# A change to a kernel

A Trainium2 kernel in raw Bass. Each change is traced through the code before it is run; then its result is given, and at the end why.

## The inputs

From the reference program:

~~~python
kernel_name = 'mk_sandwich_d1_jaxref_r4_e9ebc0'
_drawn_inputs = setup_inputs
def setup_inputs(seed: int=0):
    np.random.seed(seed)
    _w = jnp.asarray
    def _L0_attn_setup():
        import jax, jax.numpy as jnp
        import numpy as np
        B, S, HIDDEN = (2, 512, 1024)
        TP = 2
        PART = HIDDEN // TP
        NUM_HEADS = 16 // TP
        HEAD_DIM = PART // NUM_HEADS
        MASKED_BIAS = -10000.0
        key = jax.random.key(seed)
        k_x, k_wq, k_bq, k_wo, k_bo = jax.random.split(key, 5)
        x = jax.random.normal(k_x, (B, S, HIDDEN), dtype=jnp.float32)
        w_qkv = jax.random.normal(k_wq, (3 * PART, HIDDEN), dtype=jnp.float32) * 0.02
        b_qkv = jax.random.normal(k_bq, (3 * PART,), dtype=jnp.float32) * 0.02
        w_o = jax.random.normal(k_wo, (HIDDEN, PART), dtype=jnp.float32) * 0.02
        b_o = jax.random.normal(k_bo, (HIDDEN,), dtype=jnp.float32) * 0.02
        return {'x': x, 'w_qkv': w_qkv, 'b_qkv': b_qkv, 'w_o': w_o, 'b_o': b_o}
    _L0_attn_in = _L0_attn_setup()
    def _L0_ffn_setup():
        import jax, jax.numpy as jnp
        import numpy as np
        RANKS = (8, 16, 32, 64)
        TOPK = 1
        SCALING = 1.0 / 4
        key = jax.random.key(seed)
        ks = jax.random.split(key, 7)
        D_IN, D_OUT, MAX_R, N_RANKS = (1024, 1024, 64, len(RANKS))
        B_, S_ = (4, 512)
        return {'hidden_states': jax.random.normal(ks[0], (B_, S_, D_IN), jnp.float32), 'W': jax.random.normal(ks[1], (D_OUT, D_IN), jnp.float32) * 0.02, 'b': jax.random.normal(ks[2], (D_OUT,), jnp.float32) * 0.02, 'A': jax.random.normal(ks[3], (MAX_R, D_IN), jnp.float32) * 0.02, 'B': jnp.zeros((D_OUT, MAX_R), jnp.float32) + jax.random.normal(ks[4], (D_OUT, MAX_R), jnp.float32) * 0.02, 'gate_w': jax.random.normal(ks[5], (N_RANKS, D_IN), jnp.float32) * 0.02, 'gate_b': jax.random.normal(ks[6], (N_RANKS,), jnp.float32) * 0.02}
    _L0_ffn_in = _L0_ffn_setup()
    _d = {'L0_attn_x': _L0_attn_in['x'], 'L0_attn_w_qkv': _L0_attn_in['w_qkv'], 'L0_attn_b_qkv': _L0_attn_in['b_qkv'], 'L0_attn_w_o': _L0_attn_in['w_o'], 'L0_attn_b_o': _L0_attn_in['b_o'], 'L0_ffn_W': _L0_ffn_in['W'], 'L0_ffn_b': _L0_ffn_in['b'], 'L0_ffn_A': _L0_ffn_in['A'], 'L0_ffn_B': _L0_ffn_in['B'], 'L0_ffn_gate_w': _L0_ffn_in['gate_w'], 'L0_ffn_gate_b': _L0_ffn_in['gate_b']}
    _x0 = _d['L0_attn_x']
    _d['L0_attn_x'] = jax.random.normal(jax.random.fold_in(jax.random.key(seed), 1), (8, 512, 1024), dtype=_x0.dtype)
    del _x0
    return _d
def setup_inputs(seed=0):
    import zlib
    import numpy as np
    out = dict(_drawn_inputs(seed))
    spreads = {}
    factors = {'L0_ffn_b': 3.238, 'L0_ffn_gate_b': 22.242}
    for name, (base, spread) in spreads.items():
        noise = np.random.default_rng([zlib.crc32(name.encode()), seed]).standard_normal(out[name].shape)
        drawn = base * np.exp(spread * noise) if base else spread * noise
        out[name] = jnp.asarray(drawn.astype(out[name].dtype))
    for name, factor in factors.items():
        out[name] = (out[name] * factor).astype(out[name].dtype)
    return out
~~~

## The kernel

This version passes the check below. Parts that the changes do not touch are left out, as marked.

~~~python
from collections import namedtuple
from contextlib import ExitStack
import concourse.bass as bass
from concourse import mybir
ALU = mybir.AluOpType
ACT = mybir.ActivationFunctionType
AX = mybir.AxisListType
F32 = mybir.dt.float32
F32R = mybir.dt.float32r
U32 = mybir.dt.uint32
P = 128
EPS = 1e-5
MASKED = -10000.0
Programs = namedtuple("Programs", "sync gpsimd vector scalar tensor last_transposes last_values last_low", defaults=(None,) * 3)
class Constants:
    def __init__(self, nc, ctx, NG, S):
        def sb(name, shape, dt):
            return ctx.enter_context(nc.sbuf_tensor(name, shape, dt))
# ... lines 19 to 23 left out
        self.vt = sb("vt", [P, S], F32)
class Output:
    AHEAD = 4
    def __init__(self, nc, ctx, whole, S, D, PART, R, NAG):
        def sb(name, shape, dt, c=ctx):
            return c.enter_context(nc.sbuf_tensor(name, shape, dt))
        def sem(name):
            return whole.enter_context(nc.semaphore(name))
        KD, KV = D // P, PART // P
        self.R, self.KV = R, KV
        self.woh = sb("woh", [P, KV, D], F32R)
        with ExitStack() as early:
            wo_raw = sb("wo_raw", [P, KV, D], F32, early)
        self.wol = sb("wol", [P, KV, D], F32R)
        self.vraw = sb("vraw", [P, 2, KV, P], F32)
        self.vh = sb("vh", [P, 2, KV, P], F32R)
        self.vl = sb("vl", [P, 2, KV, P], F32R)
        self.wagh = sb("wagh", [P, KD, NAG], F32R)
        self.bo_s = sb("bo_s", [P, D], F32)
        with ExitStack() as early:
            wag_raw = sb("wag_raw", [P, KD, NAG], F32, early)
            B_raw = sb("B_raw", [P, D], F32, early)
        self.wagl = sb("wagl", [P, KD, NAG], F32R)
        self.Bl = sb("Bl", [P, D], F32R)
        self.Bh = sb("Bh", [P, D], F32R)
        self.y = [sb(f"y{i}", [P, D], F32) for i in range(3)]
# ... lines 50 to 57 stand in the diff
        self.x2n = sb("x2n", [P, D], F32)
        self.floats = 2 * KV * D + 6 * PART + 2 * KD * (2 * PART + S) + 6 * D
        self.stats = [small[:, 12 * c:12 * c + 12] for c in range(3)]
        row = [[36 + 5 * i + j for j in range(5)] for i in range(6)]
        self.mv = [small[:, r[0]:r[0] + 2] for r in row]
        self.var_eps = [small[:, r[2]:r[2] + 1] for r in row]
        self.rstd = [small[:, r[3]:r[3] + 1] for r in row]
        self.shift = [small[:, r[4]:r[4] + 1] for r in row]
# ... lines 66 to 74 left out
        self.v_landed = [sem(f"v_landed{i}") for i in range(2)]
        self.x_landed = [sem(f"xt_landed{i}") for i in range(2)]
        self.v_hi = sem("v_hi")
        self.v_ready = sem("v_ready")
        self.o_full = sem("o_full")
        self.y_done = sem("y_done")
        self.mv_ready = [sem(f"mv_ready{i}") for i in range(3)]
        self.ln_ready = [sem(f"ln_ready{i}") for i in range(3)]
        self.z_done = sem("z_done")
        self.x1_done = sem("x1_done")
# ... lines 85 to 87 left out
        self.x2_lo = sem("x2_lo")
        self.zf_done = sem("zf_done")
# ... lines 90 to 95 stand in the diff
        .rearrange("b p k t -> (b p) k t")
def attention_phase(nc, whole, x, wqkvT, bqk, bv, valsT, wl_late, vals_stored, ps_o, C, W, woT, bo, wagT, BT, gb):
    NB, S, D = x.shape
    E = wqkvT.shape[1]
    PART = E // 3
    HD = 64
    NH = PART // HD
    NPAIR = NH // 2
    KD = D // P
    NT = S // P
# ... lines 106 to 110 left out
    S_OFF = {3: 0, 2: 512, 0: 896, 1: 1024}
# ... lines 112 to 138 left out
    AHEAD = (1, 2, 3, 6, 7)
# ... lines 140 to 142 left out
    with ExitStack() as ctx:
        def sb(name, shape, dt, c=ctx):
            return c.enter_context(nc.sbuf_tensor(name, shape, dt))
        def sem(name):
            return whole.enter_context(nc.semaphore(name))
# ... lines 148 to 152 left out
        xs = sb("xs", [P, 3, D], F32)
# ... lines 154 to 175 left out
        stats = sb("stats", [P, NT, 12], F32)
        mv = sb("mv", [P, NT, 2], F32)
# ... lines 178 to 193 left out
        ps_t = [ctx.enter_context(nc.psum_tensor(f"ps_t{i}", [P, 512], F32)) for i in range(2)]
        ps_v = ctx.enter_context(nc.psum_tensor("ps_v", [P, 512], F32))
        x_landed = [sem(f"x_landed{i}") for i in range(NT)]
# ... lines 197 to 202 left out
        mv_ready = sem("mv_ready")
# ... lines 204 to 238 left out
        held = sem("held")
# ... lines 240 to 261 left out
        xf = x.rearrange("b s d -> (b s) d")
        vf = valsT.rearrange("b c t -> (b c) t")
        ident, mhalf, eps, vt = C.ident, C.mhalf, C.eps, C.vt
# ... lines 265 to 334 left out
            def body(b):
                sp.wait_ge(k_full, 4 * b + 1)
                for t in range(3):
                    load_x(t, b + 1)
                for h in range(SLOTS):
                    if h == 2:
                        sp.wait_ge(v_full, 4 * b + 4)
                        load_x(3, b + 1)
                    if h == 9:
                        dup_k(1, b + 1)
                    if h == 7:
                        dup_k(0, b + 1)
                        store_vals(h - 2, b)
                    if h < NH:
                        move_p(h, b)
                    if h in (2, 4):
                        dup_k(h // 2 + 1, b)
                    if 2 <= h < 6 or h > 7:
                        store_vals(h - 2, b)
                    if h == 6:
                        store_vals(h - 2, b)
                        sp.wait_ge(k_full, 4 * b + 5)
                        sp.dma_start(wl_v_late[:, :, :].bitcast(F32), wl_late[:, :, :]).then_inc(wl_back, 16)
# ... lines 358 to 422 left out
        def gpsimd(pool):
# ... lines 424 to 455 left out
            def normalise(h, b):
                q = h % 2
                pool.drain()
                for i in reversed(range(NT)):
                    at = pr[:, q, S_OFF[i]:S_OFF[i] + (i + 1) * P]
# ... lines 461 to 477 left out
            def body(b):
                for h in range(NH):
                    if h == X_SLOT:
                        split_x(0, b + 1, (0, 1))
                        split_x(1, b + 1, (2, 3))
                    denominator(h, b)
                    weights(h, b)
                    normalise(h, b)
                    if h == X_SLOT:
                        split_x(1, b + 1, (1,))
                    if h < 4:
                        layernorm(h, b + 1)
                    diagonal(h, b)
            def next_low(n):
                _, _, raw_place, hi, lo = W.chunks[n]
                pool.wait_ge(next_hi, n + 1)
                pool.tensor_tensor(lo, raw_place, hi.bitcast(F32), ALU.subtract).then_inc(next_lo_pool, 1)
            def tile_scale(c, row, n):
                pool.wait_ge(W.mv_ready[c], n + 1)
                pool.tensor_tensor(W.var_eps[row], W.mv[row][:, 1:2], eps[:, :], ALU.add)
                pool.drain()
                pool.tensor_tensor(W.rstd[row], W.var_eps[row], mhalf[:, :], ALU.pow)
                pool.drain()
                pool.tensor_scalar(W.shift[row], W.mv[row][:, 0:1], W.rstd[row], -1.0, ALU.mult, ALU.mult)\
                    .then_inc(W.ln_ready[c], 1)
            def tile_residual(n):
                pool.wait_ge(W.x_landed[0], 16 * (n + 1))
                for half in range(2):
                    pool.wait_ge(W.z_done, 2 + 2 * n + half + 1)
                    cols = slice(PART * half, PART * half + PART)
# ... lines 508 to 514 stand in the diff
                    if h >= 5:
                        if h == 6:
                            tile_scale(0, 0, 0)
# ... lines 518 to 563 left out
        def vector(dve):
# ... lines 565 to 626 left out
            def scores_mask(h, b):
                H = 8 * b + h
# ... lines 629 to 649 left out
            def vals_sum(h, b):
                H = 8 * b + h
# ... lines 652 to 869 left out
        def scalar(act):
# ... lines 871 to 934 left out
            def vals_lo_part(h, b):
                H = 8 * b + h
# ... lines 937 to 1127 left out
        def values(pe, h, b):
            H = 8 * b + h
# ... lines 1130 to 1139 left out
        def value_totals_spread(pe, h, b):
            H = 8 * b + h
# ... lines 1142 to 1151 left out
        def transpose_p(pe, h, g, b, moved=False):
            H = 8 * b + h
# ... lines 1154 to 1331 left out
            def body(b):
                for h in range(SLOTS):
                    if h < NH and h != BEHIND and h not in AHEAD:
                        scores(h, b)
                    if h == NH + 1:
                        half_step(h, 0, 0, b)
                        transpose_p(pe, NH - 1, 2, b, True)
                        half_step(h, 0, 1, b)
                    else:
                        steps(h, 0, b)
                    if h == BEHIND:
                        scores(h, b, True)
                    if h == 2:
                        value_totals(pe, b)
                    turns(h, 0, b)
                    if h >= 2:
                        values(pe, h - 2, b)
                    if 1 <= h <= NH and h not in (1, BARE, NH):
                        transpose_p(pe, h - 1, 0, b, True)
                        transpose_p(pe, h - 1, 1, b, True)
                    if h == 2:
                        value_totals_spread(pe, 0, b)
                    turns(h, 1, b)
                    if h == 1:
                        half_step(h, 1, 0, b)
                    else:
                        steps(h, 1, b)
                    if h in (1, BARE, NH):
                        transpose_p(pe, h - 1, 0, b, True)
                        transpose_p(pe, h - 1, 1, b, True)
                    if h == 1:
                        half_step(h, 1, 1, b)
                    turns(h, 2, b)
                    if h + 1 in AHEAD:
                        scores(h + 1, b)
                    if 1 <= h < NH:
                        transpose_p(pe, h - 1, 2, b, True)
# ... lines 1369 to 1432 left out
def output_phase(nc, whole, x, valsT, vals_stored, ps_o, C, W, bf, out):
    NB, S, D = x.shape
    PART = valsT.shape[1]
# ... lines 1436 to 1439 left out
    GW = NAG // 3
# ... lines 1441 to 1446 left out
    KV = PART // P
    H = 512
    LAST_PIECES = [(0, H), (H, H + H // 2), (H + H // 2, D)]
    with ExitStack() as ctx:
        def sb(name, shape, dt, c=ctx):
            return c.enter_context(nc.sbuf_tensor(name, shape, dt))
        def sem(name):
# ... lines 1454 to 1464 stand in the diff
        bf_s = sb("bf_s", [P, D], F32)
        gb_s = W.gb_s
# ... lines 1467 to 1470 left out
        um = sb("um", [P, R], F32)
        us = sb("us", [P, 2 * R], F32)
# ... lines 1473 to 1481 stand in the diff
        mv_ready, ln_ready, z_done, x1_done = W.mv_ready, W.ln_ready, W.z_done, W.x1_done
        x2n_ready, x2_full, x2_hi, x2_lo = W.x2n_ready, W.x2_full, W.x2_hi, W.x2_lo
        f_done, zf_done, out_done = W.f_done, W.zf_done, W.out_done
# ... lines 1485 to 1488 left out
        ut_full = sem("ut_full")
        ut_ready = sem("ut_ready")
# ... lines 1491 to 1496 stand in the diff
        def row(c, i):
            return i % 4 if c == 0 else 3 + c
        def sync(sp):
# ... lines 1500 to 1514 stand in the diff
                        sp.dma_start(x2r[:, :].bitcast(F32), x2n[:, :]).then_inc(x2_moved, 16)
                    if i + 1 < left:
                        sp.wait_ge(out_done, 2 + 2 * (4 * b + i + 1))
                        sp.dma_start(outf[bass.ds(b * S + i * P, P), :], x1[i % 4][:, :]).then_inc(out_stored[i % 2], 16)
                        continue
                    for piece, (lo, hi) in enumerate(LAST_PIECES):
                        sp.wait_ge(out_done, 2 + 2 * (4 * b + i) + piece + 1)
                        sp.dma_start(outf[bass.ds(b * S + i * P, P), lo:hi], x1[i % 4][:, lo:hi])\
                            .then_inc(out_stored[i % 2], 16)
# ... lines 1524 to 1530 stand in the diff
            for q in range(2):
                sp.wait_ge(out_stored[q], 16 + 16 * 2 * NB + 16 * (len(LAST_PIECES) - 1) * q)
        def gpsimd(pool):
            def layernorm_scale(c, b, i):
                r = row(c, i)
                pool.wait_ge(mv_ready[c], 4 * b + i + 1)
                pool.tensor_tensor(var_eps[r], mv[r][:, 1:2], eps[:, :], ALU.add)
                pool.drain()
                pool.tensor_tensor(rstd[r], var_eps[r], mhalf[:, :], ALU.pow)
                pool.drain()
                pool.tensor_scalar(shift[r], mv[r][:, 0:1], rstd[r], -1.0, ALU.mult, ALU.mult)\
# ... lines 1542 to 1553 stand in the diff
                    pool.wait_ge(zf_done, 2 + 2 * n + half + 1)
# ... lines 1555 to 1565 stand in the diff
                    if last and i == 3:
                        pool.wait_ge(mv_ready[2], 4 * b + i + 1)
                        pool.tensor_tensor(rstd[row(2, i)], var_eps[row(2, i)], mhalf[:, :], ALU.pow).then_inc(ln_ready[2], 1)
                        continue
                    layernorm_scale(2, b, i)
# ... lines 1571 to 1577 stand in the diff
            def half_statistics(c, t, i):
                dve.bn_stats(stats[c][:, 6 * i:6 * i + 6], t[:, H * i:H * i + H])
            def mean_and_variance(c, i):
                dve.drain()
# ... lines 1582 to 1588 stand in the diff
                                      ALU.add).then_inc(y_done, 1)
                    dve.drain()
                    half_statistics(0, at, half)
                mean_and_variance(0, i)
            def route(n):
                dve.wait_ge(u_full, n + 1)
                dve.tensor_tensor(scores[:, :], ps_f[:, 2, G0:G0 + NG], gb_s[:, :], ALU.add)
                dve.drain()
                pairs = scores[:, :].rearrange("p (a c) -> p c a", c=2)
                dve.tensor_tensor(pmax[:, :], pairs[:, 0, :], pairs[:, 1, :], ALU.max)
                dve.drain()
# ... lines 1600 to 1613 left out
            def second_layernorm(b, i):
                for half in range(2):
                    dve.wait_ge(x1_done, 2 * (4 * b + i) + 2 + half + 1)
                    half_statistics(1, x1[i % 4], half)
                mean_and_variance(1, i)
            def x2_low(b, i):
                for g in range(2):
                    dve.wait_ge(x2_hi, 2 * (4 * b + i) + g + 1)
                    dve.tensor_tensor(x2Tl[i % 2][:, 4 * g:4 * g + 4, :],
                                      ps_x[:, g, :].rearrange("p (k t) -> p k t", k=4),
                                      x2Th[i % 2][:, 4 * g:4 * g + 4, :].bitcast(F32), ALU.subtract).then_inc(x2_lo, 1)
            def v_low(b, i):
# ... lines 1626 to 1631 stand in the diff
                dve.wait_ge(bias_landed, 16)
                for m, g in enumerate(BANK_ORDER):
                    lo, hi = BANK_COLS[g]
                    dve.wait_ge(f_full, 3 * n + m + 1)
                    dve.tensor_tensor(f[:, lo:hi], ps_f[:, g, 0:hi - lo], bf_s[:, lo:hi], ALU.add).then_inc(f_done, 1)
                dve.drain()
# ... lines 1638 to 1656 left out
            def last_out(b, i):
                r = row(2, i)
                dve.bn_aggr(mv[r], bank_stats[:, :])
                dve.drain()
                dve.tensor_scalar(var_eps[r], mv[r][:, 1:2], EPS, None, ALU.add).then_inc(mv_ready[2], 1)
                dve.tensor_scalar(shift[r], mv[r][:, 0:1], -1.0, None, ALU.mult).then_inc(minus_mean, 1)
                dve.wait_ge(ln_ready[2], 4 * b + i + 1)
                for piece, (lo, hi) in enumerate(LAST_PIECES):
                    dve.wait_ge(centred, 1 if hi <= H else 2)
                    dve.scalar_tensor_tensor(out=x1[i][:, lo:hi], in0=f[:, lo:hi], scalar=rstd[r], in1=x1[i][:, lo:hi],
                                             op0=ALU.mult, op1=ALU.add).then_inc(out_done, 1)
            def body(b, last, first=False):
                for i in range(4):
# ... lines 1670 to 1679 stand in the diff
                        second_layernorm(b, i + 2)
                    if not last:
                        x2_low(b, i + 1)
# ... lines 1683 to 1688 stand in the diff
                body(b, False)
            body(NB - 1, True)
            last_out(NB - 1, 3)
        def scalar(act):
            def scaled(out_, in_, r):
                return act.activation(out_, in_, ACT.Identity, scale=rstd[r], bias=shift[r])
            def first_norm(b, i):
# ... lines 1696 to 1704 stand in the diff
                act.wait_ge(ln_ready[1], n + 1)
                for half in range(2):
                    cols = slice(H * half, H * half + H)
                    scaled(x2n[:, cols], x1[i % 4][:, cols], row(1, i)).then_inc(x2n_ready, 1)
            def x2_high(b, i):
                for g in range(2):
                    act.wait_ge(x2_full, 2 + 2 * (4 * b + i) + g + 1)
                    act.activation(x2Th[i % 2][:, 4 * g:4 * g + 4, :], ps_x[:, g, :].rearrange("p (k t) -> p k t", k=4),
                                   ACT.Copy).then_inc(x2_hi, 1)
            def v_high(b, i):
                act.wait_ge(v_landed[i % 2], 16 * (2 * b + i // 2 + 1))
# ... lines 1716 to 1720 left out
            def last_norm(n):
                act.wait_ge(ln_ready[2], n + 1)
                for half in range(2):
                    cols = slice(H * half, H * half + H)
                    scaled(f[:, cols], f[:, cols], row(2, 0)).then_inc(zf_done, 1)
            def last_centre():
                act.wait_ge(minus_mean, 1)
                for half in range(2):
                    cols = slice(H * half, H * half + H)
                    act.activation(f[:, cols], f[:, cols], ACT.Identity, bias=shift[row(2, 0)]).then_inc(centred, 1)
            def body(b, last, first=False):
                for i in range(4):
# ... lines 1733 to 1740 stand in the diff
                    if not last:
                        x2_high(b, i + 1)
                    if not (last and i + 2 > 3):
                        second_norm(b, i + 2)
                    if not (last and i == 3):
# ... lines 1746 to 1751 stand in the diff
                body(b, False)
            body(NB - 1, True)
        def tensor(pe, last_transposes, last_values):
            def attention_product(b, i):
                n = 4 * b + i
                pe.wait_ge(v_ready, n + 1)
                for half in range(2):
                    pe.wait_ge(y_done, 2 * n - 1 + half)
                    cols = slice(H * half, H * half + H)
                    for k in range(KV):
                        for a, w in ((vh, woh), (vh, wol), (vl, woh)):
# ... lines 1763 to 1768 stand in the diff
                        pe.wait_ge(x2n_ready, 2 * n + g + 1)
                        pe.wait_ge(x2_lo, 2 * n - 1 + g)
                        for k in range(4):
                            last = pe.transpose(ps_x[:, g, k * P:(k + 1) * P],
                                                x2n[:, (4 * g + k) * P:(4 * g + k + 1) * P], ident[:, :])
# ... lines 1774 to 1783 left out
            def low_rank(banks):
                for g in banks:
                    lo, hi = BANK_COLS[g]
                    for Bp in (Bh, Bl):
# ... lines 1788 to 1794 stand in the diff
                pe.wait_ge(next_lo_pool, 5)
                for m, g in enumerate(BANK_ORDER):
                    cols = slice(GW * g, GW * g + GW)
                    pe.wait_ge(f_done, 3 * n + m + 1)
                    for k in range(KD):
                        if m == 0 and k in LOW_READY:
                            pe.wait_ge(next_lo, LOW_READY[k])
                        elif m == 0 and k == KD - 1:
                            pe.wait_ge(next_lo_pool, 6)
                        for a, w in ((xh, wagh), (xh, wagl), (xl, wagh)):
                            last = pe.matmul(ps_f[:, g, 0:GW], a[:, k, :], w[:, k, cols],
                                             start=(k == 0 and a is xh and w is wagh), stop=False,
                                             skip_group_check=True)
                        if first and g == 2 and k == 1:
                            last_transposes(pe)
                        if first and g == 2 and k == KD // 2:
# ... lines 1811 to 1816 stand in the diff
                                transpose_x2(n + 1)
                        if g == 1 and k == KD // 2 - 1 and last_tiles:
                            pe.wait_ge(ut_ready, n + 1)
# ... lines 1820 to 1825 stand in the diff
                    low_rank(BANK_ORDER[2:])
                else:
                    pe.wait_ge(ut_ready, n + 1)
                    pe.wait_ge(next_lo, KV + 3)
# ... lines 1830 to 1838 stand in the diff
            body(NB - 1, True)
        return Programs(sync, gpsimd, vector, scalar, tensor)
def build(nc, valsT, wl_late, out, x, wqkvT, bqk, bv, woT, bo, wagT, bf, gb, BT):
    with ExitStack() as whole:
        C = Constants(nc, whole, gb.shape[0], x.shape[1])
        with ExitStack() as room:
            W = Output(nc, room, whole, *x.shape[1:], woT.shape[0], BT.shape[0], wagT.shape[1])
        vals_stored = whole.enter_context(nc.semaphore("vals_stored"))
        ps_o = whole.enter_context(nc.psum_tensor("ps_o", [P, 2, 512], F32))
# ... lines 1848 to 1852 left out
        def _(sp):
# ... lines 1854 to 1856 left out
        def _(pool):
# ... lines 1858 to 1860 left out
        def _(dve):
# ... lines 1862 to 1864 left out
        def _(act):
# ... lines 1866 to 1868 left out
        def _(pe):
            attention.tensor(pe)
            output.tensor(pe, attention.last_transposes, attention.last_values)
def kernel(L0_attn_x, L0_attn_w_qkv, L0_attn_b_qkv, L0_attn_w_o, L0_attn_b_o, L0_ffn_W, L0_ffn_b, L0_ffn_A,
# ... lines 1873 to 1879 left out
    part = b_qkv.shape[0] // 3
# ... lines 1881 to 1895 left out
    valsT = nc.dram_tensor("valsT", (x.shape[0], part, x.shape[1]), F32, kind="Internal").ap()
# ... lines 1897 to 1901 left out
~~~

## The check

Each version is built for the chip and then run in the instruction-level simulator with its race detector on. The run must end, and the outputs must be finite and agree with the reference within bounds. A version can fail by a data race, a semaphore race, a deadlock, NaN or inf, wrong values, a read of memory that it has not written, or a refusal by the build. The simulator fills memory that was never written with NaN and refuses most reads of bytes that still belong to an earlier tile.

## Change 1, to the kernel above

~~~diff
--- before.py
+++ after.py
@@ -50,8 +50,12 @@
         used = 2 * KD * NAG + 2 * D + D + 3 * D
         small = sb("small", [P, 2 * KD * (2 * PART + S) - used - P], F32)
         self.uT = sb("uT", [P, P], F32R)
-        self.z = sb("z", [P, D], F32)
-        self.xs = [sb("xt0", [P, D], F32)]
+        with ExitStack() as early:
+            self.z = sb("z", [P, D], F32, early)
+            self.xs = [sb("xt0", [P, D], F32, early)]
+        self.plane = {(1, 0): sb("plane1h", [P, 2, PART], F32R), (1, 1): sb("plane1l", [P, 2, PART], F32R)}
+        self.spare = small[:, 128:128 + PART]
+        self.stats_2 = small[:, 72:84]
         self.x1 = [sb("x1_0", [P, D], F32), self.y[0]]
         self.x2Th = [sb("x2Th0", [P, KD, P], F32R)]
         self.x2Tl = [sb("x2Tl0", [P, KD, P], F32R)]
@@ -90,6 +94,8 @@
         self.out_done = sem("out_done")
         self.f_done = sem("f_done")
         self.out_stored = [sem(f"out_stored{i}") for i in range(2)]
+        self.m_full = sem("m_full")
+        self.m_out = sem("m_out")
 def vals_tile(valsT, b, i):
     b, i = b + i // 4, i % 4
     return valsT.rearrange("b (k p) t -> b p k t", p=P)[bass.ds(b, 1), :, :, i * P:(i + 1) * P]\
@@ -508,7 +514,7 @@
                     pool.tensor_tensor(W.x1[n][:, cols], W.xs[0][:, cols], W.z[:, cols], ALU.add).then_inc(W.x1_done, 1)
             def last_body(b):
                 turns = ((W.z_done, 2), (W.zf_done, 2), (W.out_done, 2), (W.x2_full, 2), (W.x1_done, 2),
-                         (W.out_stored[0], 16), (W.out_stored[1], 16), (W.f_done, 3))
+                         (W.out_stored[0], 16), (W.out_stored[1], 16), (W.f_done, 3), (W.m_full, 7), (W.m_out, 7))
                 for at, (done, turn) in enumerate(turns):
                     pool.memset(hold[:, 5 + at:6 + at], 0.0).then_inc(done, turn)
                 for h in range(NH):
@@ -1454,11 +1460,12 @@
             return whole.enter_context(nc.semaphore(name))
         sb("weights_room", [P, W.floats], F32)
         wagh, wagl, woh, wol, Bh, Bl = W.wagh, W.wagl, W.woh, W.wol, W.Bh, W.Bl
-        vraw, vh, vl, bo_s, z, x2n = W.vraw, W.vh, W.vl, W.bo_s, W.z, W.x2n
+        vraw, vh, vl, bo_s, x2n = W.vraw, W.vh, W.vl, W.bo_s, W.x2n
         stats, mv, var_eps, rstd, shift = W.stats, W.mv, W.var_eps, W.rstd, W.shift
         ident, mhalf, eps, keep = C.ident, C.mhalf, C.eps, C.keep
         y = [sb("y4", [P, D], F32), *W.y[1:], sb("y3", [P, D], F32)]
-        xs = W.xs + [sb("xt1", [P, D], F32)]
+        plane = dict(W.plane)
+        plane[2, 0] = sb("plane2h", [P, 2, PART], F32R)
         x1 = W.x1 + [sb(f"x1_{i}", [P, D], F32) for i in range(2, 4)]
         x2Th = W.x2Th + [sb("x2Th1", [P, KD, P], F32R)]
         x2Tl = W.x2Tl + [sb("x2Tl1", [P, KD, P], F32R)]
@@ -1473,9 +1480,13 @@
         uT, ident_r = W.uT, C.ident_words
         x2r = sb("x2r", [P, D], F32R)
         f = sb("f", [P, D], F32)
+        for which, part in ((2, 1), (4, 0), (4, 1)):
+            plane[which, part] = sb(f"plane{which}{'hl'[part]}", [P, 2, PART], F32R)
+        spare = [sb("spare", [P, PART], F32), W.spare]
         ps_f = ctx.enter_context(nc.psum_tensor("ps_f", [P, 3, 512], F32))
         ps_x = ctx.enter_context(nc.psum_tensor("ps_x", [P, 2, 512], F32))
-        ps_u = ctx.enter_context(nc.psum_tensor("ps_u", [P, 512], F32))
+        ps_z = ctx.enter_context(nc.psum_tensor("ps_z", [P, 512], F32))
+        ps_u = ps_z
         bias_landed = sem("bias2_landed")
         v_landed, x_landed, out_stored = W.v_landed, W.x_landed, W.out_stored
         v_hi, v_ready, o_full, y_done = W.v_hi, W.v_ready, W.o_full, W.y_done
@@ -1491,6 +1502,30 @@
         f_full = sem("f_full")
         minus_mean = sem("minus_mean")
         centred = sem("centred")
+        m_full, m_out = W.m_full, W.m_out
+        plane_sum = sem("plane_sum")
+        plane_high = sem("plane_high")
+        plane_low = sem("plane_low")
+        sums_ready = sem("sums_ready")
+        first_high = sem("first_high")
+        first_ready = sem("first_ready")
+        second_high = sem("second_high")
+        second_ready = sem("second_ready")
+        PLANES = 8
+        wo = [[w[:, 2 * k:2 * k + 2, H * n:H * n + H] for w in (woh, wol)] for k, n in ((0, 0), (0, 1), (1, 0), (1, 1))]
+        WO11, WO12, WO21, WO22 = wo
+        SUM1, SUM2, SUM4 = [[plane[which, part][:, :, :] for part in range(2)] for which in (1, 2, 4)]
+        SUM3 = WO12
+        PLANE_TASKS = [(to, minuend, less, c) for to, minuend, less in
+                       ((SUM1, WO12, WO11), (SUM2, WO22, SUM1), (SUM4, WO21, SUM2), (SUM3, WO22, WO12)) for c in range(2)]
+        PAIR_ROOMS = [room[:, :, :, :].rearrange("p a (c k) t -> p (a c) k t", c=2) for room in (vh, vl)]
+        PAIR_RAW = vraw[:, :, :, :].rearrange("p a (c k) t -> p a c k t", c=2)
+        S2, S1, S3, S4 = [spare[1 - r // 2][:, 2 * P * (r % 2):2 * P * (r % 2) + 2 * P] for r in range(4)]
+        S21 = spare[1][:, :]
+        def as_chunks(flat, parts=1):
+            return flat.rearrange("p (r k t) -> p r k t", r=parts, k=2)
+        def pair_count(b, i):
+            return 2 * b - 2 + i // 2
         xf = x.rearrange("b s d -> (b s) d")
         outf = out.rearrange("b s d -> (b s) d")
         AHEAD = W.AHEAD
@@ -1500,15 +1535,21 @@
             def load_v(b, i):
                 sp.dma_start(vraw[:, i % 2, :, :], vals_tile(valsT, b, i)).then_inc(v_landed[i % 2], 16)
             def load_x(b, i):
-                sp.dma_start(xs[(i + 1) % 2][:, :], xf[bass.ds(b * S + i * P, P), :])\
-                    .then_inc(x_landed[(i + 1) % 2], 16)
-            def body(b, left):
+                sp.dma_start(x1[i % 4][:, :], xf[bass.ds(b * S + i * P, P), :]).then_inc(x_landed[(i + 1) % 2], 16)
+            def body(b, left, first=False):
                 for i in range(4):
-                    if i + AHEAD + 1 < left:
-                        sp.wait_ge(v_ready, 4 * b + i + AHEAD)
+                    if first:
+                        sp.wait_ge(v_ready, i + AHEAD + i // 3)
                         load_v(b, i + AHEAD + 1)
+                        if i == 3:
+                            load_v(b, i + AHEAD + 2)
+                    elif i % 2 and i + AHEAD + 2 < left:
+                        sp.wait_ge(second_ready, pair_count(b, i) + 1)
+                        load_v(b, i + AHEAD + 1)
+                        load_v(b, i + AHEAD + 2)
                     if i + 3 < left:
                         sp.wait_ge(x1_done, 2 * (4 * b + i) + 6)
+                        sp.wait_ge(out_stored[(i - 1) % 2], 16 + 16 * (2 * b + (i - 1) // 2 + 1))
                         load_x(b, i + 3)
                     if i + 2 < left:
                         sp.wait_ge(x2n_ready, 2 * (4 * b + i + 2) + 2)
@@ -1524,7 +1565,8 @@
             load_x(0, 2)
             sp.dma_start(bf_s[:, :], bf.partition_broadcast(P)).then_inc(bias_landed, 16)
             sp.wait_ge(vals_stored, 16 + 16 * NB * valsT.shape[1] // 64)
-            with sp.Fori(0, NB - 2) as b:
+            body(0, 12, True)
+            with sp.Fori(1, NB - 2) as b:
                 body(b, 12)
             body(NB - 2, 8)
             body(NB - 1, 4)
@@ -1542,12 +1584,36 @@
                     .then_inc(ln_ready[c], 1)
             def first_residual(b, i):
                 pool.wait_ge(x_landed[(i + 1) % 2], 16 * (2 * b + (i + 3) // 2 if i % 2 else 2 * b + i // 2))
-                if i > 1:
-                    pool.wait_ge(out_stored[i % 2], 16 * (2 * b + i // 2))
                 for half in range(2):
                     pool.wait_ge(z_done, 2 + 2 * (4 * b + i) + half + 1)
                     cols = slice(H * half, H * half + H)
-                    pool.tensor_tensor(x1[i % 4][:, cols], xs[(i + 1) % 2][:, cols], z[:, cols], ALU.add).then_inc(x1_done, 1)
+                    pool.tensor_tensor(x1[i % 4][:, cols], x1[i % 4][:, cols], y[i % 4][:, cols], ALU.add).then_inc(x1_done, 1)
+            def plane_difference(n):
+                _, minuend, less, c = PLANE_TASKS[n]
+                held = spare[c]
+                if n >= 2:
+                    pool.wait_ge(plane_low, n - 1)
+                if n == 0:
+                    pool.wait_ge(vals_stored, 16 + 16 * NB * 8)
+                else:
+                    pool.wait_ge(plane_sum, n)
+                pool.tensor_tensor(held[:, :], minuend[0][:, c, :].bitcast(F32), less[0][:, c, :].bitcast(F32), ALU.subtract)
+                pool.tensor_tensor(C.vt[:, :], minuend[1][:, c, :].bitcast(F32), less[1][:, c, :].bitcast(F32), ALU.subtract)
+                pool.drain()
+                pool.tensor_tensor(held[:, :], held[:, :], C.vt[:, :], ALU.add).then_inc(plane_sum, 1)
+            def pair_sums(b, i):
+                p = pair_count(b, i)
+                pool.wait_ge(plane_low, PLANES)
+                for s in range(2):
+                    pool.wait_ge(v_landed[s], 16 * (p + 5))
+                (A11, A12), (A21, A22) = [[PAIR_RAW[:, s, c, :, :] for c in range(2)] for s in range(2)]
+                at = [as_chunks(to)[:, 0, :, :] for to in (S1, S2, S3, S4)]
+                pool.tensor_tensor(at[0], A21, A22, ALU.add)
+                pool.tensor_tensor(at[2], A11, A21, ALU.subtract)
+                pool.drain()
+                pool.tensor_tensor(at[1], at[0], A11, ALU.subtract)
+                pool.drain()
+                pool.tensor_tensor(at[3], A12, at[1], ALU.subtract).then_inc(sums_ready, 1)
             def second_residual(b, i):
                 n = 4 * b + i
                 for half in range(2):
@@ -1555,11 +1621,16 @@
                     cols = slice(H * half, H * half + H)
                     pool.tensor_tensor(x1[i % 4][:, cols], x1[i % 4][:, cols], f[:, cols], ALU.add)\
                         .then_inc(out_done, 1)
-            def body(b, last):
+            def body(b, last, first=False):
                 for i in range(4):
+                    if not first and i % 2 == 0 and not (last and i > 0):
+                        layernorm_scale(0, b, i + 2)
+                        layernorm_scale(0, b, i + 3)
+                    if not first and not last and i % 2 == 0:
+                        pair_sums(b, i)
                     if not (last and i + 2 > 3):
                         first_residual(b, i + 2)
-                    if not (last and i + AHEAD - 1 > 3):
+                    if first and i < 3:
                         layernorm_scale(0, b, i + AHEAD - 1)
                     if not (last and i + 2 > 3):
                         layernorm_scale(1, b, i + 2)
@@ -1571,7 +1642,11 @@
                     if last:
                         pool.wait_ge(us_ready, 4 * b + i + 2)
                     second_residual(b, i)
-            with pool.Fori(0, NB - 1) as b:
+                    if first:
+                        for c in range(2):
+                            plane_difference(2 * i + c)
+            body(0, False, True)
+            with pool.Fori(1, NB - 1) as b:
                 body(b, False)
             body(NB - 1, True)
         def vector(dve, last_low):
@@ -1582,7 +1657,7 @@
                 dve.bn_aggr(mv[row(c, i)], stats[c]).then_inc(mv_ready[c], 1)
             def attention_out(b, i):
                 n, at = 4 * b + i, y[i % 4]
-                dve.wait_ge(z_done, 2 * n - 4)
+                dve.wait_ge(x1_done, 2 * n - 4)
                 for half in range(2):
                     dve.wait_ge(o_full, 2 * n + half + 1)
                     dve.tensor_tensor(at[:, H * half:H * half + H], ps_o[:, half, :], bo_s[:, H * half:H * half + H],
@@ -1626,6 +1701,56 @@
                 dve.wait_ge(v_hi, 4 * b + i + 1)
                 dve.tensor_tensor(vl[:, i % 2, :, :], vraw[:, i % 2, :, :], vh[:, i % 2, :, :].bitcast(F32),
                                   ALU.subtract).then_inc(v_ready, 1)
+            def plane_rest(n):
+                to, _, _, c = PLANE_TASKS[n]
+                dve.wait_ge(plane_high, n + 1)
+                dve.tensor_tensor(to[1][:, c, :], spare[c][:, :], to[0][:, c, :].bitcast(F32), ALU.subtract)\
+                    .then_inc(plane_low, 1)
+            def first_low(b, i):
+                p = pair_count(b, i)
+                dve.wait_ge(first_high, p + 1)
+                rooms_h, rooms_l = PAIR_ROOMS
+                dve.tensor_tensor(rooms_l[:, 0, :, :], PAIR_RAW[:, 0, 0, :, :], rooms_h[:, 0, :, :].bitcast(F32), ALU.subtract)
+                dve.tensor_tensor(rooms_l[:, 1:3, :, :], as_chunks(S21, 2), rooms_h[:, 1:3, :, :].bitcast(F32), ALU.subtract)
+                dve.tensor_tensor(rooms_l[:, 3, :, :], as_chunks(S3)[:, 0, :, :], rooms_h[:, 3, :, :].bitcast(F32), ALU.subtract)\
+                    .then_inc(first_ready, 1)
+            def second_low(b, i):
+                p = pair_count(b, i)
+                dve.wait_ge(second_high, p + 1)
+                rooms_h, rooms_l = PAIR_ROOMS
+                dve.tensor_tensor(rooms_l[:, 0:2, :, :], PAIR_RAW[:, :, 1, :, :], rooms_h[:, 0:2, :, :].bitcast(F32), ALU.subtract)
+                dve.tensor_tensor(rooms_l[:, 2, :, :], as_chunks(S4)[:, 0, :, :], rooms_h[:, 2, :, :].bitcast(F32), ALU.subtract)\
+                    .then_inc(second_ready, 1)
+            def pair_begun(b, i):
+                p, (y1, y2) = pair_count(b, i), (y[i], y[i + 1])
+                dve.wait_ge(x1_done, 2 * (4 * b + i) + 6)
+                dve.wait_ge(m_full, 7 * p + 8)
+                dve.tensor_tensor(y1[:, 0:H], ps_o[:, 0, :], bo_s[:, H:D], ALU.add)
+                dve.tensor_tensor(y2[:, 0:H], ps_o[:, 0, :], bo_s[:, 0:H], ALU.add).then_inc(m_out, 1)
+                dve.drain()
+                dve.wait_ge(m_full, 7 * p + 9)
+                dve.tensor_tensor(y1[:, H:D], ps_o[:, 1, :], y1[:, 0:H], ALU.add).then_inc(m_out, 1)
+            def pair_middle(b, i):
+                p, (y1, y2) = pair_count(b, i), (y[i - 1], y[i])
+                dve.wait_ge(m_full, 7 * p + 11)
+                dve.tensor_tensor(y2[:, H:D], ps_o[:, 1, :], y1[:, 0:H], ALU.add).then_inc(m_out, 1)
+                dve.drain()
+                dve.tensor_tensor(y2[:, H:D], ps_z[:, :], y2[:, H:D], ALU.add).then_inc(m_out, 1)
+            def pair_ended(b, i):
+                p, (y1, y2) = pair_count(b, i), (y[i - 1], y[i])
+                dve.wait_ge(m_full, 7 * p + 12)
+                dve.tensor_tensor(y1[:, 0:H], ps_o[:, 0, :], bo_s[:, 0:H], ALU.add).then_inc(m_out, 1)
+                dve.wait_ge(m_full, 7 * p + 13)
+                dve.tensor_tensor(y2[:, 0:H], ps_o[:, 1, :], y2[:, 0:H], ALU.add).then_inc(m_out, 1)
+                dve.wait_ge(m_full, 7 * p + 14)
+                dve.tensor_tensor(y1[:, H:D], ps_z[:, :], y1[:, H:D], ALU.add).then_inc(m_out, 1)
+                dve.drain()
+                for at, of in ((y1, stats[0]), (y2, W.stats_2)):
+                    for half in range(2):
+                        dve.bn_stats(of[:, 6 * half:6 * half + 6], at[:, H * half:H * half + H])
+                dve.drain()
+                dve.bn_aggr(mv[row(0, i + 3)], stats[0]).then_inc(mv_ready[0], 1)
+                dve.bn_aggr(mv[row(0, i + 4)], W.stats_2).then_inc(mv_ready[0], 1)
             def ffn_out(b, i):
                 n = 4 * b + i
                 dve.wait_ge(out_done, 2 + 2 * n)
@@ -1670,10 +1795,14 @@
                     route(4 * b + i)
                     if first and i == 0:
                         last_low(dve)
-                    if not last:
+                    if first:
                         v_low(b, i + AHEAD)
-                    if not (last and i + AHEAD - 1 > 3):
                         attention_out(b, i + AHEAD - 1)
+                    elif not last and i % 2 == 0:
+                        first_low(b, i)
+                    elif not last:
+                        pair_middle(b, i)
+                        second_low(b, i)
                     if last and i < 3:
                         x2_low(b, i + 1)
                     if not (last and i + 2 > 3):
@@ -1683,6 +1812,17 @@
                         ffn_out(b, i)
                     else:
                         last_ffn_out(b, i)
+                    if first and i < 3:
+                        plane_rest(2 * i)
+                        plane_rest(2 * i + 1)
+                    elif first:
+                        attention_out(b, i + AHEAD)
+                        plane_rest(2 * i)
+                        plane_rest(2 * i + 1)
+                    elif not last and i % 2 == 0:
+                        pair_begun(b, i)
+                    elif not last:
+                        pair_ended(b, i)
             dve.wait_ge(W.gb_landed, 16)
             body(0, False, True)
             with dve.Fori(1, NB - 1) as b:
@@ -1696,9 +1836,29 @@
                 n = 4 * b + i
                 act.wait_ge(ln_ready[0], n + 1)
                 for half in range(2):
-                    act.wait_ge(x1_done, 2 * n + half + 1)
                     cols = slice(H * half, H * half + H)
-                    scaled(z[:, cols], y[i % 4][:, cols], row(0, i)).then_inc(z_done, 1)
+                    scaled(y[i % 4][:, cols], y[i % 4][:, cols], row(0, i)).then_inc(z_done, 1)
+            def plane_top(n):
+                to, _, _, c = PLANE_TASKS[n]
+                act.wait_ge(plane_sum, n + 1)
+                if to is SUM3:
+                    act.wait_ge(o_full, 2 * (2 * AHEAD))
+                act.activation(to[0][:, c, :], spare[c][:, :], ACT.Copy).then_inc(plane_high, 1)
+            def first_top(b, i):
+                p = pair_count(b, i)
+                act.wait_ge(sums_ready, p + 1)
+                act.wait_ge(o_full, 2 * (2 * AHEAD))
+                act.wait_ge(m_full, 7 * p + 7)
+                rooms = PAIR_ROOMS[0]
+                act.activation(rooms[:, 0, :, :], PAIR_RAW[:, 0, 0, :, :], ACT.Copy)
+                act.activation(rooms[:, 1:3, :, :], as_chunks(S21, 2), ACT.Copy)
+                act.activation(rooms[:, 3, :, :], as_chunks(S3)[:, 0, :, :], ACT.Copy).then_inc(first_high, 1)
+            def second_top(b, i):
+                p = pair_count(b, i)
+                act.wait_ge(m_full, 7 * p + 10)
+                rooms = PAIR_ROOMS[0]
+                act.activation(rooms[:, 0:2, :, :], PAIR_RAW[:, :, 1, :, :], ACT.Copy)
+                act.activation(rooms[:, 2, :, :], as_chunks(S4)[:, 0, :, :], ACT.Copy).then_inc(second_high, 1)
             def second_norm(b, i):
                 n = 4 * b + i
                 act.wait_ge(x2_full, 2 + 2 * n)
@@ -1733,8 +1893,12 @@
                     n = 4 * b + i
                     if not (last and i + 2 > 3):
                         first_norm(b, i + 2)
-                    if not last and not (first and i == 0):
+                    if first and i > 0:
                         v_high(b, i + AHEAD)
+                    elif not first and not last and i % 2 == 0:
+                        first_top(b, i)
+                    elif not first and not last:
+                        second_top(b, i)
                     if last and i < 3:
                         x2_high(b, i + 1)
                     u_transposed(n)
@@ -1746,6 +1910,9 @@
                         last_norm(n)
                     else:
                         last_centre()
+                    if first:
+                        plane_top(2 * i)
+                        plane_top(2 * i + 1)
             second_norm(0, 1)
             body(0, False, True)
             with act.Fori(1, NB - 1) as b:
@@ -1763,6 +1930,37 @@
                             last = pe.matmul(ps_o[:, half, :], a[:, i % 2, k, :], w[:, k, cols],
                                              start=(k == 0 and a is vh and w is woh), stop=(k == KV - 1 and a is vl))
                     last.then_inc(o_full, 1)
+            def pair_product(room, w, bank, start, stop):
+                rooms_h, rooms_l = PAIR_ROOMS
+                for k in range(2):
+                    for a, part in ((rooms_h, 0), (rooms_h, 1), (rooms_l, 0)):
+                        last = pe.matmul(bank, a[:, room, k, :], w[part][:, k, :],
+                                         start=(start and k == 0 and a is rooms_h and part == 0),
+                                         stop=(stop and k == 1 and a is rooms_l), skip_group_check=True)
+                last.then_inc(m_full, 1)
+            def pair_first(b, i):
+                p = pair_count(b, i)
+                pe.wait_ge(plane_low, PLANES)
+                pe.wait_ge(y_done, 2 * 2 * AHEAD)
+                pe.wait_ge(first_ready, p + 1)
+                pe.wait_ge(m_out, 7 * p + 5)
+                pair_product(0, WO11, ps_o[:, 0, :], True, True)
+                pe.wait_ge(m_out, 7 * p + 6)
+                pair_product(1, SUM2, ps_o[:, 1, :], True, True)
+                pe.wait_ge(m_out, 7 * p + 7)
+                pair_product(2, SUM1, ps_z[:, :], True, True)
+            def pair_third(b, i):
+                pe.wait_ge(m_out, 7 * pair_count(b, i) + 9)
+                pair_product(3, SUM3, ps_o[:, 1, :], False, True)
+            def pair_second(b, i):
+                p = pair_count(b, i)
+                pe.wait_ge(second_ready, p + 1)
+                pe.wait_ge(m_out, 7 * p + 8)
+                pair_product(0, WO21, ps_o[:, 0, :], False, True)
+                pe.wait_ge(m_out, 7 * p + 10)
+                pair_product(1, SUM4, ps_o[:, 1, :], False, True)
+                pe.wait_ge(m_out, 7 * p + 11)
+                pair_product(2, WO22, ps_z[:, :], False, True)
             def transpose_x2(n):
                 if isinstance(n, int) and n == 1:
                     for g in range(2):
@@ -1788,7 +1986,8 @@
                         last = pe.matmul(ps_f[:, g, 0:hi - lo], uT[:, :], Bp[:, lo:hi], start=False,
                                          stop=(Bp is Bl), skip_group_check=True)
                     last.then_inc(f_full, 1)
-            def ffn(b, i, last_tiles, first=False):
+            def ffn(b, i, last_tiles, first_tiles):
+                first = first_tiles and i == 0
                 n = 4 * b + i
                 xh, xl = x2Th[i % 2], x2Tl[i % 2]
                 pe.wait_ge(x2_lo, 2 * n + 2)
@@ -1811,6 +2010,8 @@
                             last_values(pe)
                         if g == 1 and k == (0 if last_tiles else KD - 3):
                             pe.wait_ge(us_ready, n + 1)
+                            if not first_tiles:
+                                pe.wait_ge(m_out, 7 * pair_count(b, i) + (11 if i % 2 and not last_tiles else 7))
                             pe.transpose(ps_u[:, 0:P].bitcast(F32R), us[:, :].bitcast(F32R), ident_r[:, :])\
                                 .then_inc(ut_full, 1)
                             if not last_tiles:
@@ -1820,6 +2021,8 @@
                             low_rank(BANK_ORDER[:2])
                     if g == 2:
                         last.then_inc(u_full, 1)
+                        if i % 2 and not first_tiles and not last_tiles:
+                            pair_third(b, i)
                     if g == 0 and last_tiles and i < 3:
                         transpose_x2(n + 1)
                 if last_tiles:
@@ -1830,9 +2033,13 @@
                     low_rank(BANK_ORDER)
             def body(b, last, first=False):
                 for i in range(4):
-                    ffn(b, i, last, first and i == 0)
-                    if not last:
+                    ffn(b, i, last, first)
+                    if first:
                         attention_product(b, i + AHEAD)
+                    elif not last and i % 2 == 0:
+                        pair_first(b, i)
+                    elif not last:
+                        pair_second(b, i)
             body(0, False, True)
             with pe.Fori(1, NB - 1) as b:
                 body(b, False)
~~~

### Trace

1. Hunks, in order.
- `Output`: `z` and `xt0` become early allocations; `plane1h`/`plane1l` follow; `spare` and `stats_2` are slices of `small`.
- Semaphores `m_full`, `m_out`, each pre-incremented by 7 in `last_body`.
- `output_phase` buffers: `xt1` goes; `plane2h`, `plane2l`, `plane4h`, `plane4l`, `spare` come; PSUM `ps_u` is now an alias of `ps_z`.
- New semaphores, plane tasks and the rooms over `vh`/`vl`.
- sync: `load_x` targets `x1`; `load_v` goes in pairs from b=1 on.
- gpsimd: in-place residual, `plane_difference`, `pair_sums`, moved `layernorm_scale` calls.
- vector: `plane_rest`, `first_low`, `second_low`, `pair_begun`, `pair_middle`, `pair_ended`.
- scalar: in-place `first_norm`, `plane_top`, `first_top`, `second_top`.
- tensor: seven products per pair of tiles, a new wait before the `ps_u` transpose.

2. Space in the W room. D=1024, PART=512, so `[P, 2, PART]` is 4096 B, the size of `z` and of `xt0`. The two planes take their two places and `W.floats` still fits. The attention phase uses `z` and `xt0` only for tiles 0 and 1. `plane_top(0)` writes after `plane_sum`, which the same Pool queue posts after `tile_residual` and after `vals_stored`. `spare` is columns 128:640 and `stats_2` 72:84 of `small`. Whether lines 66-74 slice the same columns is not printed. In `output_phase` the net growth is 4 planes + 2048 B − `xt1` = 14336 B; the whole total cannot be formed from the printed lines. PSUM is 3 + 2 + 1 + 2 = 8 banks, as before.

3. Loads into `x1`. Does `load_x(b, i + 3)` overwrite a row still being stored? It reuses the slot of tile 4b+i−1. At b=1, i=0 that is tile 3, odd queue, second odd store: 16 + 32 = 48. The wait is `16 + 16 * (2 * b + (i - 1) // 2 + 1)` = 16 + 16·2 = 48. At b=0, i=0 it is 16, already given by `last_body`. The count agrees. `load_x(0, 2)` now lands in `x1_2` instead of `xt1`. Whether an attention buffer lies there at that time depends on omitted lines.

4. In-place `y`. `attention_out` waits `x1_done, 2 * n - 4`. With the initial 2, tile n−4's residual ends at 2 + 2(n−3) = 2n−4. This closes the reuse of `y[i % 4]`. `first_norm` writes `y` after `ln_ready[0]`, which follows the statistics reads. Pool reads after `z_done`.

5. Planes. Tasks n=0..7 alternate c. Task 4 reads SUM2 at c=0 and waits `plane_low, n - 1` = 3, which is task 2's completion. Task 6 reads WO12 at c=0 and `plane_top(6)` then overwrites that half. Task 7 reads c=1 only. Products for tiles 0..7 read `woh`/`wol`, and `o_full` reaches 16 after tile 7, equal to `2 * (2 * AHEAD)`. `plane_top(6)` therefore cannot overtake them. The Vector engine reaches `v_low(0,7)` and `attention_out(0,6)` before its `plane_rest` calls of i=3, so no cycle forms there.

6. Pair loads and sums. Tiles 8 and 9 are loaded at b=0, i=3, after `v_ready` 3+4+1 = 8. `v_landed[s]` is then 80 each; `pair_sums(1, 0)` has p = 0 and waits 16·5 = 80. For p=1 the load waits `second_ready` 1, so `vraw` and `spare` are free. `first_top` waits `m_full` 7p+7, the previous pair's last product. `second_top` waits 7p+10, the third product, and leaves room 3 alone. The operand rooms are ordered.

7. The algebra of one pair. Tiles give A11, A12 (first) and A21, A22 (second). Pool forms S1 = A21+A22, S2 = S1−A11, S3 = A11−A21, S4 = A12−S2. The planes are T1 = B12−B11, T2 = B22−T1, SUM4 = B21−T2, T3 = B22−B12. Products in order:
- 1: M1 = A11·B11 in `ps_o[0]`;
- 2: M6 = S2·T2 in `ps_o[1]`;
- 3: M5 = S1·T1 in `ps_z`;
- 4: M7 = S3·T3 added to `ps_o[1]`;
- 5: M2 = A12·B21 added to `ps_o[0]`;
- 6: A22·SUM4 added to `ps_o[1]`;
- 7: M3 = S4·B22 into `ps_z` with `False, True`, no start.

The right-hand half of the first tile must be M1+M6+M5+M3. On the Vector side, `pair_begun` leaves `y1[:, H:D]` = M6+M1+bias. `pair_middle` adds `ps_z` to `y2[:, H:D]` only. `pair_ended` does `y1[:, H:D]`, `ps_z[:, :]`, `y1[:, H:D]`. So M5 must still be in `ps_z` beneath M3 at step 7. The other three quarters come out right: M1+M2, M1+M6+M7+A22·SUM4, and M1+M6+M7+M5.

8. Does M5 survive in `ps_z` from product 3 to product 7? Take b=1, p=0. At i=0 PE runs `ffn(1,0)`, then `pair_first`, which leaves M5 in `ps_z`. At i=1 PE runs `ffn(1,1)` first. After bank g=2 it issues `pair_third`. Then at g == 1, k == KD−3, it waits `m_out` ≥ 7·0 + 11 and issues `pe.transpose(ps_u[:, 0:P].bitcast(F32R), ...)`. `ps_u = ps_z`, so this writes columns 0:128 of the bank holding M5. Value 11 is 7 plus the four increments up to the end of `pair_middle`: the wait covers the Vector read of M5 into `y2`, and nothing copies M5 for `y1`. `pair_second` follows after the whole `ffn`.

9. What product 7 meets. The transpose replaces M5 in columns 0:128. If it carries the start flag, the Trainium skill's PSUM page says that flag clears the written bits of the whole 2 KiB bank on the quadrants written, and that a matmul without it overwrites where a bit is clear and adds where it is set. Columns 128:512 would then become M3 alone, and columns 0:128 M3 plus transposed `us`. If it carries no start flag, columns 0:128 still do not hold M5. On either reading `y1[:, H:D]` is wrong for the first tile of every pair, from tile 8 up to the last pair in b=NB−2. The values are finite.

10. Could that defect hide? `y1` goes to `bn_stats`, is scaled by its own layernorm and added to x, then runs through the FFN. M5 is comparable in size to the other terms of that sum, and layernorm rescales the row to unit spread. The error is thus large in a quarter of a pair's values, and spreads over the tile through mean and variance.

11. Remaining waits. For even i the transpose waits 7p+7, the previous pair's last `m_out`. `pair_middle` waits for `pair_third`, which PE issues after g=2 and before the transpose; `pair_third` needs `m_out` 9 from `pair_begun` at the end of i=0. That closes without a cycle. Low-rank products wait `ut_ready`, so product 7 comes after the scalar read of `ps_u`. `layernorm_scale(0, 1, 2)` and `(0, 1, 3)` wait `mv_ready[0]` 7 and 8, given by `attention_out(0,6)` and `(0,7)`. At i=2 tiles 8 and 9 come from `pair_ended` at i=1. The counts agree.

12. Weighing. The loss of M5 happens on every schedule, since PE program order alone puts the transpose between products 3 and 7. Two lesser risks rest on omitted lines: SBUF space, and the early landing of `load_x(0, 2)` in `x1_2`. The forecast is a run that ends with finite outputs that disagree with the reference.

Verdict before the run: it gives wrong values (chance of passing: 6 in 100).

### Result

The version deadlocked.

~~~text
DeadlockException: Deadlock detected!
simulate(): machine quiescent with 49 timeline(s) still parked — deadlock:
  core 0 I-1431: parked on SemWait { wait: SyncWait { sync_type: semaphore, id: 114, ant_name: Some("mv_ready2"), wait_mode: sem_ge_imm, wait_value: Some(31), wait_reg: None }, receive_overhead_ns: 35 }
  core 0 I-2961: parked on SemWait { wait: SyncWait { sync_type: semaphore, id: 220, ant_name: Some("f_full"), wait_mode: sem_ge_imm, wait_value: Some(91), wait_reg: None }, receive_overhead_ns: 7 }
  core 0 I-3863: parked on SemWait { wait: SyncWait { sync_type: semaphore, id: 218, ant_name: Some("ut_full"), wait_mode: sem_ge_imm, wait_value: Some(31), wait_reg: None }, receive_overhead_ns: 8 }
  core 0 I-573: parked on SemWait { wait: SyncWait { sync_type: semaphore, id: 125, ant_name: Some("out_done"), wait_mode: sem_ge_imm, wait_value: Some(64), wait_reg: None }, receive_overhead_ns: 0 }
[cut]
~~~

## Trying a fix

The message stops at tile 30 (b=7, i=2): Pool waits `mv_ready2` 31, Vector `f_full` 3·30+1 = 91, Scalar `ut_full` 31, sync `out_done` 64. No PE line is printed before the cut. The added wait before the `ps_u` transpose explains all four: there `pair_count(7, 2)` is 13, so it asks `m_out` 7·13+7 = 98. Pairs run only for b=1..6, twelve of them, so `m_out` ends at 7+7·12 = 91. Tiles 28 and 29 ask 91 and pass; tile 31 would stick too. In the last body every tile must ask for pair 11's end, `pair_count(b, 0)`. Separately, step 8's loss of M5 remains: `pair_middle` must add it to `y1` before the transpose, and product 7 must then start afresh.

~~~diff
--- before.py
+++ after.py
@@ -1736,5 +1736,6 @@
                 dve.tensor_tensor(y2[:, H:D], ps_o[:, 1, :], y1[:, 0:H], ALU.add).then_inc(m_out, 1)
                 dve.drain()
-                dve.tensor_tensor(y2[:, H:D], ps_z[:, :], y2[:, H:D], ALU.add).then_inc(m_out, 1)
+                dve.tensor_tensor(y2[:, H:D], ps_z[:, :], y2[:, H:D], ALU.add)
+                dve.tensor_tensor(y1[:, H:D], ps_z[:, :], y1[:, H:D], ALU.add).then_inc(m_out, 1)
             def pair_ended(b, i):
                 p, (y1, y2) = pair_count(b, i), (y[i - 1], y[i])
@@ -1961,5 +1962,5 @@
                 pair_product(1, SUM4, ps_o[:, 1, :], False, True)
                 pe.wait_ge(m_out, 7 * p + 11)
-                pair_product(2, WO22, ps_z[:, :], False, True)
+                pair_product(2, WO22, ps_z[:, :], True, True)
             def transpose_x2(n):
                 if isinstance(n, int) and n == 1:
@@ -2012,5 +2013,5 @@
                             pe.wait_ge(us_ready, n + 1)
                             if not first_tiles:
-                                pe.wait_ge(m_out, 7 * pair_count(b, i) + (11 if i % 2 and not last_tiles else 7))
+                                pe.wait_ge(m_out, 7 * pair_count(b, 0 if last_tiles else i) + (11 if i % 2 and not last_tiles else 7))
                             pe.transpose(ps_u[:, 0:P].bitcast(F32R), us[:, :].bitcast(F32R), ident_r[:, :])\
                                 .then_inc(ut_full, 1)
~~~

All four last tiles now wait for 91, which `m_out` reaches. M5 enters both `y1` and `y2` before count 7p+11 lets the transpose overwrite it, and M3 starts afresh. The increment moves to the later Vector read, so the seven counts per pair stay; no space is added. What remains is a race, or a clash with left-out lines such as the slices of `small`, that the deadlock hid. A pass is the likelier outcome. Chance of passing: 72 in 100.

The patched version passed the check.

The run confirms that the three edits together pass; it was not on a chip. No run tested one edit alone, and wrong values from the lost M5 were never seen in a run. The patch cures the fault, keeps the shared bank and all seven products, and gives up nothing that the change set out to do. That every tile "must ask for pair 11's end" is too strong: PE issues the tiles in order, so a wait for 91 at tile 28 also covers tiles 29 to 31. What no tile may ask is more than 91.

## Why change 1 failed

The rule is the code's arithmetic: a `wait_ge` above the sum of all increments, the preset one included, never passes. A chip would hang too; the Trainium skill's page on debugging hangs names unsatisfiable semaphore waits as a cause. Before the change `ps_u` had a PSUM tensor of its own, and neither `m_out` nor this wait existed.

The second fault follows from the alias `ps_u = ps_z`: a partial sum that a later matmul is to add to has to stay untouched in its bank with its written bits still set, or be read out for the sums that need it before another write over it; here product 7 must then start afresh. The old separate `ps_u` gave no such overlap.

The trace in hindsight. Step 11 went wrong. It said "For even i the transpose waits 7p+7, the previous pair's last `m_out`", assuming that each `pair_count` names a pair that follows a real one. It never ran `body(NB - 1, True)`. The printed code had everything needed: `x` of shape (8, 512, 1024), pair steps only under `not last`, and `2 * b - 2 + i // 2`. Step 12's "a run that ends" fell with it.

Steps 7 to 9 found a second fault that the code supports. Its wrong values were not shown by a run, because the deadlock came first.

To carry over. When a wait added to a shared tile routine takes its count from a loop index, evaluate it on every trip that reaches it, a peeled last body included, and check that the increments that do not themselves depend on that wait, a preset one included, reach the count. A finding elsewhere does not excuse skipping that trip.
